# A change to a kernel

A Trainium2 kernel in Tile for eight cores. Each change is traced through the code before it is run; then its result is given, and at the end why.

## The inputs

From the reference program:

~~~python
kernel_name = 'mk_seq_preln_d1_jaxref_r8_76c04f'
_drawn_inputs = setup_float32
def setup_float32(seed: int=0):
    np.random.seed(seed)
    _w = jnp.asarray
    def _L0_attn_setup():
        import jax, jax.numpy as jnp
        import numpy as np
        D_MODEL = 128
        H = 16
        DH = D_MODEL // H
        WIN = 7
        PAD = WIN // 2
        B, L = (2, 512)
        key = jax.random.key(0)
        ks = jax.random.split(key, 12)
        s = lambda k, shape: jax.random.normal(k, shape, dtype=jnp.float32) * 0.02
        return {'x': jax.random.normal(ks[0], (B, L, D_MODEL), dtype=jnp.float32), 'wq': s(ks[1], (D_MODEL, D_MODEL)), 'wk': s(ks[2], (D_MODEL, D_MODEL)), 'wv': s(ks[3], (D_MODEL, D_MODEL)), 'wo': s(ks[4], (D_MODEL, D_MODEL)), 'bo': s(ks[5], (D_MODEL,)), 'cw1': s(ks[6], (H, 32, 1)), 'cb1': s(ks[7], (H, 32)), 'cw2': s(ks[8], (H, 32, 32)), 'cb2': s(ks[9], (H, 32)), 'cw3': s(ks[10], (H, 1, 32)), 'cb3': s(ks[11], (H, 1))}
    _L0_attn_in = _L0_attn_setup()
    def _L0_ffn_setup():
        import jax, jax.numpy as jnp
        import numpy as np
        HIDDEN = 128
        FFN = 512
        NUM_EXPERTS = 8
        TOP_K = 2
        BATCH, SEQ = (2, 256)
        key = jax.random.key(0)
        ks = jax.random.split(key, 6)
        s_h = 1.0 / np.sqrt(HIDDEN)
        s_f = 1.0 / np.sqrt(FFN)
        return {'hidden_states': jax.random.normal(ks[0], (BATCH, SEQ, HIDDEN), jnp.float32), 'gate_w': jax.random.uniform(ks[1], (HIDDEN, NUM_EXPERTS), jnp.float32, -s_h, s_h), 'gate_b': jax.random.uniform(ks[2], (NUM_EXPERTS,), jnp.float32, -s_h, s_h), 'w1': jax.random.uniform(ks[3], (NUM_EXPERTS, HIDDEN, FFN), jnp.float32, -s_h, s_h), 'w3': jax.random.uniform(ks[4], (NUM_EXPERTS, HIDDEN, FFN), jnp.float32, -s_h, s_h), 'w2': jax.random.uniform(ks[5], (NUM_EXPERTS, FFN, HIDDEN), jnp.float32, -s_f, s_f)}
    _L0_ffn_in = _L0_ffn_setup()
    _d = {'L0_attn_x': _L0_attn_in['x'], 'L0_attn_wq': _L0_attn_in['wq'], 'L0_attn_wk': _L0_attn_in['wk'], 'L0_attn_wv': _L0_attn_in['wv'], 'L0_attn_wo': _L0_attn_in['wo'], 'L0_attn_bo': _L0_attn_in['bo'], 'L0_attn_cw1': _L0_attn_in['cw1'], 'L0_attn_cb1': _L0_attn_in['cb1'], 'L0_attn_cw2': _L0_attn_in['cw2'], 'L0_attn_cb2': _L0_attn_in['cb2'], 'L0_attn_cw3': _L0_attn_in['cw3'], 'L0_attn_cb3': _L0_attn_in['cb3'], 'L0_ffn_gate_w': _L0_ffn_in['gate_w'], 'L0_ffn_gate_b': _L0_ffn_in['gate_b'], 'L0_ffn_w1': _L0_ffn_in['w1'], 'L0_ffn_w3': _L0_ffn_in['w3'], 'L0_ffn_w2': _L0_ffn_in['w2']}
    _x0 = _d['L0_attn_x']
    _d['L0_attn_x'] = jax.random.normal(jax.random.fold_in(jax.random.key(0), 1), (4, 1024, 128), dtype=_x0.dtype)
    del _x0
    return _d
def setup_float32(seed=0):
    import zlib
    import numpy as np
    out = dict(_drawn_inputs(seed))
    spreads = {}
    factors = {'L0_attn_wq': 8.0,
     'L0_attn_wk': 8.0,
     'L0_attn_wv': 2.694,
     'L0_attn_cw1': 64.0,
     'L0_attn_cb1': 64.0,
     'L0_attn_cw2': 64.0,
     'L0_attn_cb2': 64.0,
     'L0_attn_cw3': 64.0,
     'L0_ffn_gate_b': 3.245,
     'L0_attn_cb3': 8.0}
    for name, (base, spread) in spreads.items():
        noise = np.random.default_rng([zlib.crc32(name.encode()), seed]).standard_normal(out[name].shape)
        drawn = base * np.exp(spread * noise) if base else spread * noise
        out[name] = jnp.asarray(drawn.astype(out[name].dtype))
    for name, factor in factors.items():
        out[name] = (out[name] * factor).astype(out[name].dtype)
    return out
def setup_inputs():
    return {k: jnp.asarray(v).astype(jnp.bfloat16) for k, v in setup_float32(0).items()}
~~~

## The kernel

This version passes the check below.

~~~python
from concourse import mybir
import concourse.bass as bass
from concourse.ap import AP
from concourse.libnrt import CoreAddress, get_dma_mask_from_physical, logical_to_physical_core_id
F32 = mybir.dt.float32
BF = mybir.dt.bfloat16
U32 = mybir.dt.uint32
ALU = mybir.AluOpType
ACTF = mybir.ActivationFunctionType
AX = mybir.AxisListType
ET = mybir.EngineType
P = 128
D = 128
H = 16
W = 7
T = 512
NE = 8
FF = 512
EPS = 1e-5
def input_shard_spec():
    return {"L0_attn_x": (("core_a", "core_b"), None, None)}
def win(tile_ap, start, n):
    base = tile_ap[:, start:start + n]
    return AP(base.tensor, base.offset, [list(base.ap[0]), [1, W], [1, n]])
def bc(ap, axis, n):
    a = ap.unsqueeze(axis)
    s = list(a.shape)
    s[axis] = n
    return a.to_broadcast(s)
def kernel(tc, ins, outs):
    nc = tc.nc
    out = outs[0]
    I = {k.replace("L0_attn_", "").replace("L0_ffn_", "f_"): v[(slice(None),) * len(v.shape)] for k, v in ins.items()}
    x = I["x"]
    V, S, G, PE, SP = nc.vector, nc.scalar, nc.gpsimd, nc.tensor, nc.sync
    from contextlib import ExitStack
    with ExitStack() as es:
        cst = es.enter_context(tc.sbuf_pool(name="cst", bufs=1))
        wk = es.enter_context(tc.sbuf_pool(name="wk", bufs=2))
        hp = es.enter_context(tc.sbuf_pool(name="hp", bufs=4))
        ps = es.enter_context(tc.tile_pool(name="ps", bufs=1, space=bass.MemoryType.PSUM))
        def sb(shape, dt, name):
            return cst.tile(shape, dt, name=name)
        def bank(b, shape, dt=F32):
            return ps.tile(shape, dt, name="bank%d" % b, tag="bank%d" % b)
        half = SP.partition_id() % 2
        halfv = V.partition_id() % 2
        hmask = sb([6, 2], F32, "hmask")
        V.memset(hmask[:], 1.0)
        G.affine_select(out=hmask[:, 0:1], in_=hmask[:, 0:1], pattern=[[0, 1]], compare_op=ALU.is_ge, fill=0.0, base=-3, channel_multiplier=1)
        G.affine_select(out=hmask[:, 1:2], in_=hmask[:, 1:2], pattern=[[0, 1]], compare_op=ALU.is_ge, fill=0.0, base=2, channel_multiplier=-1)
        xs = sb([P, 2, 2, D], BF, "xs")
        xr = x[0, bass.ds(half * T, T), :].rearrange("(c p j) d -> c p (j d)", p=P, c=2)
        xh = sb([6, D], BF, "xh")
        wn = sb([P, 4, D], BF, "wn")
        cw2s = sb([P, 4, 32], BF, "cw2s")
        cw1s = sb([P, 4], BF, "cw1s")
        cb1s = sb([P, 4], BF, "cb1s")
        cb2s = sb([P, 4], BF, "cb2s")
        cw3s = sb([P, 4], BF, "cw3s")
        cb3s = sb([1, H], BF, "cb3s")
        bob = sb([1, D], BF, "bob")
        gws = sb([P, NE], BF, "gws")
        gbs = sb([1, NE], BF, "gbs")
        w1s = sb([P, NE, FF], BF, "w1s")
        w3s = sb([P, NE, FF], BF, "w3s")
        w2s = sb([P, NE, 4, D], BF, "w2s")
        with nc.allow_non_contiguous_dma(reason="tiny"):
            S.dma_start(out=cw1s[:], in_=I["cw1"].rearrange("(t h) j o -> (h j) (t o)", h=4))
            S.dma_start(out=cb1s[:], in_=I["cb1"].rearrange("(t h) j -> (h j) t", h=4))
            S.dma_start(out=cw2s[:], in_=I["cw2"].rearrange("(t h) j i -> (h j) t i", h=4))
        for i, k in enumerate(("wq", "wk", "wv")):
            S.dma_start(out=wn[:, i], in_=I[k][:, :])
        for c in range(2):
            SP.dma_start(out=xs[:, c].rearrange("p j d -> p (j d)"), in_=xr[c])
        SP.dma_start(out=xh[:], in_=x[0, 509:515, :])
        with nc.allow_non_contiguous_dma(reason="tiny"):
            SP.dma_start(out=cb2s[:], in_=I["cb2"].rearrange("(t h) j -> (h j) t", h=4))
            SP.dma_start(out=cw3s[:], in_=I["cw3"].rearrange("(t h) o i -> (h i) (t o)", h=4))
        SP.dma_start(out=cb3s[:], in_=I["cb3"].rearrange("h o -> o h"))
        SP.dma_start(out=wn[:, 3], in_=I["wo"][:, :])
        for e0, e1 in ((0, 2), (2, 4), (4, 6), (6, 8)):
            SP.dma_start(out=w1s[:, e0:e1], in_=I["f_w1"][e0:e1].rearrange("e d f -> d e f"))
            SP.dma_start(out=w3s[:, e0:e1], in_=I["f_w3"][e0:e1].rearrange("e d f -> d e f"))
            SP.dma_start(out=w2s[:, e0:e1].rearrange("p e c d -> p e (c d)"),
                         in_=I["f_w2"][e0:e1].rearrange("e (p c) d -> p e (c d)", c=4))
        def stats(dst, src, rows=P):
            st = wk.tile([P, 6], F32, name="lnst", bufs=4)
            V.bn_stats(st[:rows], src)
            V.bn_aggr(dst, st[:rows])
        def rstd(mv, n):
            rs = wk.tile([P, n], F32, name="lnrs%d" % n)
            G.tensor_scalar(rs[:], mv[:, :, 1], EPS, 1.0, ALU.add, ALU.mult)
            G.tensor_tensor(rs[:], rs[:], mhalf[:, 0:n], ALU.pow)
            return rs
        B = {}
        def lnapply(dst, src, mv, rs):
            return V.tensor_scalar(dst, src, mv, rs, ALU.subtract, ALU.mult)
        g1 = sb([P, 4, W], F32, "g1")
        h1c = sb([P, 4, W], BF, "h1c")
        g2 = sb([P, 4, W], F32, "g2")
        h2c = sb([P, 4, W], F32, "h2c")
        warm = sb([P, 1], F32, "warm")
        cw3m = sb([P, 4, 4], BF, "cw3m")
        gm = sb([P, W, 4, 4], BF, "gm")
        cmx = sb([P, H], F32, "cmx")
        cz = sb([P, W, H], F32, "cz")
        csum = sb([P, H], F32, "csum")
        conn2 = sb([P, 2, W, H], BF, "conn2")
        wT = sb([P, 4, D], BF, "wT")
        xnT = sb([P, T + 6], BF, "xnT")
        qT = sb([P, T], BF, "qT")
        kT = sb([P, T + 6], BF, "kT")
        vT = sb([P, T + 6], BF, "vT")
        xnh = sb([6, D], BF, "xnh")
        xn1 = [sb([P, 2, D], BF, "xn1%d" % c) for c in range(2)]
        utri = sb([P, P], BF, "utri")
        io8 = sb([P, NE], F32, "io8")
        io1 = sb([P, P, 4], BF, "io1")
        every = sb([P, 8, 2, 2, D], BF, "every")
        cc = es.enter_context(tc.collective(replica_groups=[list(range(8))], shared_outs=[every[:]], sems=2))
        of = out.rearrange("b s d -> (b s) d").rearrange("(r c p j) d -> c p r (j d)", p=P, r=8, c=2)
        def p_xn1(c):
            for j in range(2):
                lnapply(xn1[c][:, j], xs[:, c, j], mv1[:, 2 * c + j, 0:1], B["rs1", c][:, j:j + 1])
        def p_pt(c, b):
            B["p", c] = bank(b, [P, 2, P], BF)
            for j in range(2):
                PE.transpose(B["p", c][:, j], xn1[c][:, j], idb[:])
        def p_xnT(c, eng):
            eng(xnT[:, 3 + c * 256:3 + (c + 1) * 256].rearrange("d (p j) -> d j p", j=2), B["p", c][:])
        def p_mm(i, c, b):
            o, n = (3 + c * 256, 256) if i == 0 else (c * 262, 262 - c * 6)
            B["m", i, c] = bank(b, [P, n])
            PE.matmul(B["m", i, c][:], lhsT=wT[:, i], rhs=xnT[:, o:o + n], start=True, stop=True)
        def p_ev(i, c, eng):
            o, n = (c * 256, 256) if i == 0 else (c * 262, 262 - c * 6)
            eng((qT, kT, vT)[i][:, o:o + n], B["m", i, c][:])
        def pair(shape, dt, name):
            return [sb(shape, dt, "%s%d" % (name, c)) for c in range(2)]
        prod, ee, u2, fw = pair([P, W, 256], BF, "prod"), pair([P, 2, W, H], BF, "ee"), pair([P, 2, 2, W * H], BF, "u2"), pair([P, 2, W, H], BF, "fw")
        mx, z, den = pair([P, 2, H], F32, "mx"), pair([P, 2, W, H], F32, "z"), pair([P, 2, H], F32, "den")
        fwT, prod2 = pair([W * H, 256], BF, "fwT"), pair([P, W, 256], BF, "prod2")
        x2, xn2, xn2T, mv2 = pair([P, 2, D], F32, "x2"), pair([P, 2, D], BF, "xn2"), pair([P, 256], BF, "xn2T"), pair([P, 2, 2], F32, "mv2")
        m8, i8, oh, sel = pair([P, 2, 8], F32, "m8"), pair([P, 2, 8], U32, "i8"), pair([P, 2, 2, NE], BF, "oh"), pair([P, 2, NE], BF, "sel")
        posm, Gt, Ct = pair([P, 2, NE], BF, "posm"), pair([P, 2, 2, P, 4], BF, "Gt"), pair([P, 2, 2, P, 4], BF, "Ct")
        owt = pair([P, 2, 2, NE], F32, "owt")
        dl, th, ww, cw = pair([P, 2], F32, "dl"), pair([P, 2], F32, "th"), pair([P, 2, 2], F32, "ww"), pair([P, 2, NE], BF, "cw")
        xg, ysb, CT, mines = pair([P, NE, P], BF, "xg"), pair([P, NE, P], BF, "ysb"), pair([P, 2, NE, P], BF, "CT"), pair([P, 2, D], BF, "mine")
        def warm_pe(n, b, N=4):
            w_ = bank(b, [P, 4, P])
            for _ in range(n):
                PE.matmul(w_[:, 0:N], lhsT=ones[:], rhs=bc(ones[:], 1, N), start=True, stop=True)
        def s_prod(c, h, eng=V):
            t = c * 256 + h[0]
            n = h[1] - h[0]
            eng.tensor_tensor(prod[c][:, :, h[0]:h[1]], bc(qT[:, t:t + n], 1, W), win(kT, t, n), ALU.mult)
        def s_sc(c, j, b):
            if j == 0:
                B["sc", c] = bank(b, [P, 2, W, H])
            for w in range(W):
                PE.matmul(B["sc", c][:, j, w], lhsT=prod[c][:, w, j * P:(j + 1) * P], rhs=hB[:], start=True, stop=True)
        def s_mx(c):
            V.tensor_reduce(mx[c][:], B["sc", c][:].rearrange("p j w h -> p j h w"), AX.X, ALU.max)
        def s_z(c):
            V.tensor_tensor(z[c][:], B["sc", c][:], bc(mx[c][:], 2, W), ALU.subtract)
        def s_ee(c):
            S.activation(ee[c][:], z[c][:], ACTF.Exp, scale=float(8.0 ** -0.5))
        def s_u2(c):
            V.tensor_tensor(u2[c][:], bc(ee[c][:].rearrange("p j w h -> p j (w h)"), 1, 2), bc(conn2[:].rearrange("p k w h -> p k (w h)"), 2, 2), ALU.mult)
        def s_den(c):
            V.tensor_reduce(den[c][:], u2[c][:, 1].rearrange("p j (w h) -> p j h w", w=W), AX.X, ALU.add)
        def s_rec(c):
            V.reciprocal(den[c][:], den[c][:])
        def s_fw(c):
            V.tensor_tensor(fw[c][:], u2[c][:, 0].rearrange("p j (w h) -> p j w h", w=W), bc(den[c][:], 2, W), ALU.mult)
        def s_pft(c, b):
            B["pft", c] = bank(b, [W * H, 2, P], BF)
            for j in range(2):
                PE.transpose(B["pft", c][:, j], fw[c][:, j].rearrange("p w h -> p (w h)"), idb[:])
        def s_fwT(c):
            S.copy(fwT[c][:], B["pft", c][:].rearrange("q j p -> q (j p)"))
        def s_pa(c, b):
            B["pa", c] = bank(b, [P, 2, D])
            for j in range(2):
                PE.matmul(B["pa", c][:, j], lhsT=idb[:], rhs=xs[:, c, j], start=(j == 0), stop=False, skip_group_check=True)
                PE.matmul(B["pa", c][:, j], lhsT=ones[0:1, :], rhs=bob[:], start=False, stop=False, skip_group_check=True)
        def s_pf(c, g, b):
            B["pf", c, g] = bank(b, [P, 2, 256])
            for w in range(2 * g, min(2 * g + 2, W)):
                PE.matmul(B["pf", c, g][:, w - 2 * g], lhsT=esel[:, w], rhs=fwT[c][:], start=True, stop=True)
        def s_fx(c, g):
            n = min(2, W - 2 * g)
            fx = hp.tile([P, 2, 256], BF, name="fx")
            S.copy(fx[:, 0:n], B["pf", c, g][:, 0:n])
            B["pf", c, g] = fx
        def s_p2(c, g):
            n = min(2, W - 2 * g)
            V.tensor_tensor(prod2[c][:, 2 * g:2 * g + n], B["pf", c, g][:, 0:n], win(vT, c * 256, 256)[:, 2 * g:2 * g + n], ALU.mult)
        def s_proj(c, g, last=False):
            ws = range(2 * g, min(2 * g + 2, W))
            for w in ws:
                for j in range(2):
                    PE.matmul(B["pa", c][:, j], lhsT=prod2[c][:, w].rearrange("d (p j) -> d j p", j=2)[:, j], rhs=wT[:, 3], start=False, stop=(last and w == ws[-1]), skip_group_check=True)
        def s_stats(c):
            sts = [wk.tile([P, 6], F32, name="lnst", bufs=4) for _ in range(2)]
            for j in range(2):
                V.bn_stats(sts[j][:], B["pa", c][:, j])
            for j in range(2):
                V.bn_aggr(mv2[c][:, j], sts[j][:])
        def s_rstd(c):
            B["rs", c] = rstd(mv2[c], 2)
        def s_apply(c):
            for j in range(2):
                lnapply(xn2[c][:, j], B["pa", c][:, j], mv2[c][:, j, 0:1], B["rs", c][:, j:j + 1])
        def s_x2(c):
            S.copy(x2[c][:], B["pa", c][:])
        def s_pt(c, b):
            B["pt", c] = bank(b, [P, 2, P], BF)
            for j in range(2):
                PE.transpose(B["pt", c][:, j], xn2[c][:, j], idb[:])
        def s_xn2T(c):
            S.copy(xn2T[c][:], B["pt", c][:].rearrange("d j p -> d (j p)"))
        def s_pgb(c, b):
            B["pg", c] = bank(b, [P, 2, NE])
            PE.matmul(B["pg", c][:], lhsT=ones[0:1, :], rhs=bc(gbs[:], 1, 2), start=True, stop=False, skip_group_check=True)
        def s_pg(c):
            for j in range(2):
                PE.matmul(B["pg", c][:, j], lhsT=xn2T[c][:, j * P:(j + 1) * P], rhs=gws[:], start=False, stop=True, skip_group_check=True)
        def s_top(c):
            for j in range(2):
                V.max(m8[c][:, j], B["pg", c][:, j])
            for j in range(2):
                V.max_index(i8[c][:, j], m8[c][:, j], B["pg", c][:, j])
        def s_oh(c):
            V.tensor_tensor(oh[c][:], bc(bc(io8[:], 1, 2), 1, 2), bc(i8[c][:, :, 0:2].rearrange("p j k -> p k j"), 3, NE), ALU.is_equal)
        def s_sel(c):
            V.tensor_tensor(sel[c][:], oh[c][:, 0], oh[c][:, 1], ALU.add)
        def s_pp(c, b):
            pp = B["pp", c] = bank(b, [P, 2, NE])
            for l, j, i in ((utri, 0, 0), (ones, 1, 0), (utri, 1, 1)):
                for k in range(2):
                    PE.matmul(pp[:, j], lhsT=l[:], rhs=oh[c][:, k, i], start=(i == 0 and k == 0), stop=(i == j and k == 1))
        def s_posm(c):
            V.tensor_tensor(posm[c][:], B["pp", c][:], sel[c][:], ALU.mult)
        def s_G(c, q):
            V.tensor_tensor(Gt[c][:, q], bc(io1[:], 1, 2), bc(posm[c][:, :, 4 * q:4 * q + 4], 2, P), ALU.is_equal)
        def s_gw(c):
            G.tensor_tensor(dl[c][:], m8[c][:, :, 0], m8[c][:, :, 1], ALU.subtract)
            S.activation(th[c][:], dl[c][:], ACTF.Tanh, scale=0.5)
            G.tensor_scalar(ww[c][:, 0], th[c][:], 0.5, 0.5, ALU.mult, ALU.add)
            G.tensor_scalar(ww[c][:, 1], th[c][:], -0.5, 0.5, ALU.mult, ALU.add)
            G.tensor_tensor(owt[c][:], oh[c][:], bc(ww[c][:], 3, NE), ALU.mult)
            G.tensor_tensor(cw[c][:], owt[c][:, 0], owt[c][:, 1], ALU.add)
        def s_C(c, q):
            for j in range(2):
                G.tensor_tensor(Ct[c][:, q, j], Gt[c][:, q, j], bc(cw[c][:, j, 4 * q:4 * q + 4], 1, P), ALU.mult)
        def s_px(c, q, b):
            B["px", c, q] = bank(b, [P, P, 4])
            for j in range(2):
                PE.matmul(B["px", c, q][:], lhsT=xn2[c][:, j], rhs=Gt[c][:, q, j], start=(j == 0), stop=(j == 1))
        def s_xg(c, q):
            S.copy(xg[c][:, 4 * q:4 * q + 4], B["px", c, q][:].rearrange("d s e -> d e s"))
        def s_pct(c, q, b):
            B["pct", c, q] = bank(b, [P, 2, 4, P], BF)
            for e in range(4):
                for j in range(2):
                    PE.transpose(B["pct", c, q][:, j, e], Ct[c][:, q, j, :, e], idb[:])
        def s_CT(c, q, j, eng=None):
            (eng or S.copy)(CT[c][:, j, 4 * q:4 * q + 4], B["pct", c, q][:, j])
        def m_up(k):
            c, e = k // NE, k % NE
            p1 = B["p1", k] = bank(k % 2, [P, 4, P])
            p3 = B["p3", k] = bank(2 + k % 2, [P, 4, P])
            for f in range(4):
                PE.matmul(p1[:, f], lhsT=w1s[:, e].rearrange("d (p c) -> d c p", c=4)[:, f], rhs=xg[c][:, e], start=True, stop=True)
            for f in range(4):
                PE.matmul(p3[:, f], lhsT=w3s[:, e].rearrange("d (p c) -> d c p", c=4)[:, f], rhs=xg[c][:, e], start=True, stop=True)
        def m_s1(k):
            B["s1", k] = hp.tile([P, 4, P], BF, name="s1")
            S.activation(B["s1", k][:], B["p1", k][:], ACTF.Silu)
        def m_hh(k):
            B["hh", k] = hp.tile([P, 4, P], BF, name="hh")
            V.tensor_tensor(B["hh", k][:], B["s1", k][:], B["p3", k][:], ALU.mult)
        def m_down(k, b):
            c, e = k // NE, k % NE
            if e % 4 == 0:
                B["ys", k // 4] = bank(b, [P, 4, P])
            for f in range(4):
                PE.matmul(B["ys", k // 4][:, e % 4], lhsT=B["hh", k][:, f], rhs=w2s[:, e, f], start=(f == 0), stop=(f == 3))
        def s_ysb(c, e0, e1):
            S.copy(ysb[c][:, e0:e1], B["ys", 2 * c + e0 // 4][:, e0 % 4:(e1 - 1) % 4 + 1])
        def s_yp(c, b):
            B["yp", c] = bank(b, [P, 2, D])
        def s_scat(c, e0, e1):
            for e in range(e0, e1):
                for j in range(2):
                    PE.matmul(B["yp", c][:, j], lhsT=CT[c][:, j, e], rhs=ysb[c][:, e], start=(e == 0 and j == 0), stop=(e == NE - 1), skip_group_check=True)
        def s_mine(c):
            V.tensor_tensor(mines[c][:], B["yp", c][:], x2[c][:], ALU.add)
        ordered = dict(engines={ET.PE, ET.Activation, ET.DVE, ET.Pool})
        def send(c):
            mine = mines[c]
            for arm in tc.SwitchCoreId([ET.Pool, ET.SP], n=128):
                r = arm.logical % 8
                base = arm.logical - r
                dst = logical_to_physical_core_id(base, 0)
                if r == 0:
                    if c == 0:
                        cc.wait_entry_barrier(synchronizes=[every[:]])
                    G.tensor_copy(every[:, 0, c], mine[:])
                    tot = sum(bin(get_dma_mask_from_physical(logical_to_physical_core_id(base + q, 0), dst)).count("1") for q in range(1, 8))
                    cc.wait_inc(cc.sems[c], tot, acquire=[every[:, :, c]])
                    SP.dma_start(out=of[c], in_=every[:, :, c].rearrange("p r j d -> p r (j d)"))
                else:
                    me = logical_to_physical_core_id(arm.logical, 0)
                    pa_ = CoreAddress.from_physical(dst)
                    cc.remote_dma(every[:, r, c], mine[:], remote_sem=cc.sems[c], pid=pa_.pnc, routing_id=pa_.rid,
                                  dma_engine_mask=get_dma_mask_from_physical(me, dst))
        A_, V_ = S.copy, V.tensor_copy
        with tc.manual_schedule(**ordered):
            ones = sb([P, P], BF, "ones")
            V.memset(ones[:], 1.0)
            esel = sb([W * H, W, P], BF, "esel")
            V.memset(esel[:].rearrange("q w d -> q (w d)"), 1.0)
            idb = sb([P, P], BF, "idb")
            G.affine_select(out=idb[:], in_=ones[:], pattern=[[-1, P]], compare_op=ALU.is_equal, fill=0.0, base=0, channel_multiplier=1)
            posi = sb([P, P], mybir.dt.int32, "posi")
            G.iota(posi[:], pattern=[[1, P]], base=0, channel_multiplier=0)
            tl = sb([P, 1], F32, "tl")
            S.activation(tl[:], ones[:, 0:1], ACTF.Gelu)
            mhalf = sb([P, 5], F32, "mhalf")
            V.memset(mhalf[:], -0.5)
            G.affine_select(out=esel[:].rearrange("q w (h d) -> q w h d", d=8), in_=esel[:].rearrange("q w (h d) -> q w h d", d=8),
                            pattern=[[-16, W], [-1, H], [0, 8]], compare_op=ALU.is_equal, fill=0.0, base=0, channel_multiplier=1)
            hB = sb([P, H], BF, "hB")
            G.affine_select(out=hB[:], in_=ones[:, 0:H], pattern=[[-8, H]], compare_op=ALU.is_ge, fill=0.0, base=0, channel_multiplier=1)
            G.affine_select(out=hB[:], in_=hB[:], pattern=[[8, H]], compare_op=ALU.is_ge, fill=0.0, base=7, channel_multiplier=-1)
            m4 = sb([P, 4], BF, "m4")
            pos = sb([P, W], F32, "pos")
            hI = sb([6, 6], BF, "hI")
            bd = sb([P, 4, P], BF, "bd")
            V.memset(bd[:].rearrange("p a b -> p (a b)"), 0.0)
            mv1 = sb([P, 5, 2], F32, "mv1")
            V.memset(mv1[:], 1.0)
            V.tensor_scalar(pos[:], posi[:, 0:W], 1.0 / 6.0, None, ALU.mult)
            V.tensor_scalar(hI[:], idb[0:6, 0:6], hmask[:, bass.ds(halfv, 1)], None, ALU.mult)
            warm_pe(7, 4)
            st1 = [wk.tile([P, 6], F32, name="st1", bufs=5) for _ in range(5)]
            for j in range(2):
                V.bn_stats(st1[j][:], xs[:, 0, j])
            for j in range(2):
                V.bn_aggr(mv1[:, j], st1[j][:])
            B["rs1", 0] = rstd(mv1[:, 0:2], 2)
            for j in range(2):
                V.bn_stats(st1[2 + j][:], xs[:, 1, j])
            V.bn_stats(st1[4][0:6], xh[:])
            for j in range(2):
                V.bn_aggr(mv1[:, 2 + j], st1[2 + j][:])
            V.bn_aggr(mv1[0:6, 4], st1[4][0:6])
            B["rs1", 1] = rstd(mv1[:, 2:5], 3)
            pw = bank(5, [P, 3, D], BF)
            for i in range(3):
                PE.transpose(pw[:, i], wn[:, i], idb[:])
            V.tensor_tensor(g1[:], bc(cw1s[:], 2, W), bc(pos[:], 1, 4), ALU.mult)
            V.tensor_tensor(g1[:], g1[:], bc(cb1s[:], 2, W), ALU.add)
            S.activation(h1c[:], g1[:], ACTF.Gelu)
            p_xn1(0)
            for h in range(4):
                r = slice(32 * h, 32 * h + 32)
                V.transpose(out=bd[r, :, r], in_=cw2s[r, :, :])
            p_pt(0, 2)
            p_xnT(0, A_)
            A_(wT[:, 0:3], pw[:, 0:3])
            pc2 = bank(0, [P, 4, W])
            for t in range(4):
                PE.matmul(pc2[:, t], lhsT=bd[:, t], rhs=h1c[:, t], start=True, stop=True)
            p_xn1(1)
            lnapply(xnh[:], xh[:], mv1[0:6, 4, 0:1], B["rs1", 1][0:6, 2:3])
            V.tensor_tensor(g2[:], pc2[:], bc(cb2s[:], 2, W), ALU.add)
            S.activation(h2c[:], g2[:], ACTF.Gelu)
            G.affine_select(out=m4[:], in_=ones[:, 0:4], pattern=[[-32, 4]], compare_op=ALU.is_ge, fill=0.0, base=0, channel_multiplier=1)
            G.affine_select(out=m4[:], in_=m4[:], pattern=[[32, 4]], compare_op=ALU.is_ge, fill=0.0, base=31, channel_multiplier=-1)
            G.dma_start(out=bob[:], in_=I["bo"].unsqueeze(0))
            G.dma_start(out=gws[:], in_=I["f_gate_w"][:, :])
            G.dma_start(out=gbs[:], in_=I["f_gate_b"].unsqueeze(0))
            p_mm(0, 0, 6)
            p_pt(1, 3)
            pth = bank(0, [P, 6])
            PE.matmul(pth[:], lhsT=xnh[:], rhs=hI[:], start=True, stop=True)
            p_ev(0, 0, A_)
            p_xnT(1, V_)
            V_(xnT[:, 0:3], pth[:, 0:3])
            V_(xnT[:, T + 3:T + 6], pth[:, 3:6])
            S.activation(warm[:], h2c[:, 0, 0:1], ACTF.Exp)
            p_mm(1, 0, 7)
            p_mm(0, 1, 1)
            p_mm(1, 1, 2)
            V.tensor_tensor(cw3m[:], bc(cw3s[:], 2, 4), bc(m4[:], 1, 4), ALU.mult)
            V.tensor_tensor(gm[:], bc(h2c[:].rearrange("p t w -> p w t"), 3, 4), bc(cw3m[:], 1, W), ALU.mult)
            p_ev(1, 0, V_)
            pc3 = bank(5, [P, W, H])
            PE.matmul(pc3[:], lhsT=ones[:], rhs=gm[:].rearrange("p w t h -> p (w t h)"), start=True, stop=False)
            PE.matmul(pc3[:], lhsT=ones[0:1, :], rhs=bc(cb3s[:], 1, W), start=False, stop=True)
            s_prod(0, (0, 128))
            s_sc(0, 0, 4)
            s_prod(0, (128, 256))
            s_sc(0, 1, 4)
            V.tensor_reduce(cmx[:], pc3[:].rearrange("p w h -> p h w"), AX.X, ALU.max)
            V.tensor_tensor(cz[:], pc3[:], bc(cmx[:], 1, W), ALU.subtract)
            S.activation(cz[:], cz[:], ACTF.Exp)
            p_ev(0, 1, A_)
            p_ev(1, 1, A_)
            s_prod(1, (0, 128), G)
            s_prod(1, (128, 256), G)
            p_mm(2, 0, 3)
            p_mm(2, 1, 6)
            pwo = bank(0, [P, D], BF)
            PE.transpose(pwo[:], wn[:, 3], idb[:])
            s_pa(0, 7)
            warm_pe(4, 5)
            s_mx(0)
            s_z(0)
            s_ee(0)
            p_ev(2, 0, A_)
            p_ev(2, 1, A_)
            A_(wT[:, 3], pwo[:])
            V.tensor_reduce(csum[:], cz[:].rearrange("p w h -> p h w"), AX.X, ALU.add)
            V.reciprocal(csum[:], csum[:])
            V.tensor_tensor(cz[:], cz[:], bc(csum[:], 1, W), ALU.mult)
            V_(conn2[:, 0], cz[:])
            V.tensor_scalar(conn2[:, 1], cz[:], 1e-9, None, ALU.add)
            G.affine_select(out=utri[:], in_=ones[:], pattern=[[1, P]], compare_op=ALU.is_ge, fill=0.0, base=0, channel_multiplier=-1)
            G.tensor_copy(io8[:], posi[:, 0:NE])
            G.iota(io1[:], pattern=[[1, P], [0, 4]], base=1, channel_multiplier=0, allow_small_or_imprecise_dtypes=True)
            s_u2(0)
            s_den(0)
            s_rec(0)
            s_fw(0)
            s_pft(0, 5)
            s_fwT(0)
            s_sc(1, 0, 6)
            s_sc(1, 1, 6)
            s_mx(1)
            s_z(1)
            s_ee(1)
            for g, b in enumerate((0, 2, 1, 3)):
                s_pf(0, g, b)
            s_fx(0, 1)
            s_p2(0, 0)
            s_u2(1)
            s_fx(0, 2)
            s_p2(0, 1)
            s_proj(0, 0)
            s_p2(0, 3)
            s_proj(0, 1)
            s_p2(0, 2)
            s_proj(0, 3, False)
            s_proj(0, 2, True)
            S.activation(warm[:], ee[1][:, 0, 0, 0:1], ACTF.Silu)
            s_den(1)
            s_rec(1)
            warm_pe(2, 3)
            s_stats(0)
            s_rstd(0)
            s_fw(1)
            s_pft(1, 4)
            s_fwT(1)
            s_pgb(0, 0)
            s_pa(1, 6)
            s_apply(0)
            s_pt(0, 5)
            s_xn2T(0)
            s_pf(1, 0, 2)
            s_pf(1, 1, 3)
            s_pg(0)
            s_x2(0)
            s_fx(1, 0)
            s_fx(1, 1)
            s_p2(1, 0)
            s_top(0)
            s_pf(1, 2, 2)
            s_pf(1, 3, 3)
            s_oh(0)
            s_pp(0, 1)
            s_fx(1, 2)
            s_fx(1, 3)
            s_sel(0)
            s_proj(1, 0)
            s_p2(1, 1)
            s_posm(0)
            s_G(0, 0)
            s_px(0, 0, 4)
            s_xg(0, 0)
            s_gw(0)
            s_G(0, 1)
            s_p2(1, 2)
            s_p2(1, 3)
            m_up(0)
            s_px(0, 1, 5)
            s_proj(1, 1)
            s_proj(1, 2, False)
            s_proj(1, 3, True)
            m_s1(0)
            s_xg(0, 1)
            m_hh(0)
            for k in range(1, 13):
                m_up(k)
                if k >= 2:
                    m_down(k - 2, (4, 5, 4, 5)[(k - 2) // 4])
                if k == 1:
                    s_stats(1)
                    s_rstd(1)
                    s_C(0, 0)
                    s_C(0, 1)
                if k == 2:
                    s_x2(1)
                    s_apply(1)
                    s_pgb(1, 5)
                    s_pt(1, 7)
                if k == 3:
                    s_xn2T(1)
                    s_pg(1)
                if k == 4:
                    s_top(1)
                    s_oh(1)
                    s_pp(1, 7)
                if k == 5:
                    s_sel(1)
                    s_posm(1)
                    s_gw(1)
                    s_G(1, 0)
                    s_pct(0, 0, 6)
                if k == 6:
                    s_ysb(0, 0, 4)
                    s_CT(0, 0, 0)
                    s_px(1, 0, 7)
                if k == 7:
                    s_CT(0, 0, 1)
                    s_pct(0, 1, 4)
                    s_xg(1, 0)
                    s_G(1, 1)
                    s_C(1, 0)
                    s_C(1, 1)
                if k == 8:
                    s_CT(0, 1, 0)
                    s_px(1, 1, 6)
                if k == 9:
                    s_CT(0, 1, 1)
                    s_xg(1, 1)
                    s_yp(0, 7)
                    s_scat(0, 0, 4)
                if k == 10:
                    s_ysb(0, 4, 8)
                if k == 11:
                    s_scat(0, 4, 8)
                    s_pct(1, 0, 6)
                if k == 12:
                    s_CT(1, 0, 0)
                m_s1(k)
                m_hh(k)
                if k == 12:
                    s_mine(0)
        send(0)
        with tc.manual_schedule(**ordered):
            for k in range(13, 18):
                if k < 16:
                    m_up(k)
                m_down(k - 2, (4, 5, 4, 5)[(k - 2) // 4])
                if k == 13:
                    s_CT(1, 0, 1)
                    s_pct(1, 1, 7)
                if k == 14:
                    s_CT(1, 1, 0)
                if k == 15:
                    s_ysb(1, 0, 4)
                    s_yp(1, 6)
                if k < 16:
                    m_s1(k)
                    m_hh(k)
                if k == 15:
                    s_CT(1, 1, 1)
                if k == 16:
                    s_scat(1, 0, 4)
                    s_ysb(1, 4, 6)
            s_scat(1, 4, 6)
            s_ysb(1, 6, 8)
            s_scat(1, 6, 8)
            s_mine(1)
        send(1)
~~~

## The check

Each version is built for the chip and then run in the instruction-level simulator with its race detector on. The run must end, and the outputs must be finite and agree with the reference within bounds. A version can fail by a data race, a semaphore race, a deadlock, NaN or inf, wrong values, a read of memory that it has not written, or a refusal by the build. The simulator fills memory that was never written with NaN and refuses most reads of bytes that still belong to an earlier tile. Tile gives a tile its slot at its first write; tiles of one tag take their slots in the order in which the code first writes them, while other ready work may be reordered; a deadlock over slots is found when the kernel is built.

## Change 1, to the kernel above

~~~diff
--- before.py
+++ after.py
@@ -245,9 +245,11 @@
             V.tensor_tensor(posm[c][:], B["pp", c][:], sel[c][:], ALU.mult)
         def s_G(c, q):
             V.tensor_tensor(Gt[c][:, q], bc(io1[:], 1, 2), bc(posm[c][:, :, 4 * q:4 * q + 4], 2, P), ALU.is_equal)
-        def s_gw(c):
+        def s_dl(c):
             G.tensor_tensor(dl[c][:], m8[c][:, :, 0], m8[c][:, :, 1], ALU.subtract)
+        def s_th(c):
             S.activation(th[c][:], dl[c][:], ACTF.Tanh, scale=0.5)
+        def s_cw(c):
             G.tensor_scalar(ww[c][:, 0], th[c][:], 0.5, 0.5, ALU.mult, ALU.add)
             G.tensor_scalar(ww[c][:, 1], th[c][:], -0.5, 0.5, ALU.mult, ALU.add)
             G.tensor_tensor(owt[c][:], oh[c][:], bc(ww[c][:], 3, NE), ALU.mult)
@@ -345,7 +347,7 @@
             V.memset(mv1[:], 1.0)
             V.tensor_scalar(pos[:], posi[:, 0:W], 1.0 / 6.0, None, ALU.mult)
             V.tensor_scalar(hI[:], idb[0:6, 0:6], hmask[:, bass.ds(halfv, 1)], None, ALU.mult)
-            warm_pe(7, 4)
+            warm_pe(9, 4)
             st1 = [wk.tile([P, 6], F32, name="st1", bufs=5) for _ in range(5)]
             for j in range(2):
                 V.bn_stats(st1[j][:], xs[:, 0, j])
@@ -358,20 +360,21 @@
             for j in range(2):
                 V.bn_aggr(mv1[:, 2 + j], st1[2 + j][:])
             V.bn_aggr(mv1[0:6, 4], st1[4][0:6])
-            B["rs1", 1] = rstd(mv1[:, 2:5], 3)
-            pw = bank(5, [P, 3, D], BF)
-            for i in range(3):
-                PE.transpose(pw[:, i], wn[:, i], idb[:])
             V.tensor_tensor(g1[:], bc(cw1s[:], 2, W), bc(pos[:], 1, 4), ALU.mult)
             V.tensor_tensor(g1[:], g1[:], bc(cb1s[:], 2, W), ALU.add)
             S.activation(h1c[:], g1[:], ACTF.Gelu)
+            B["rs1", 1] = rstd(mv1[:, 2:5], 3)
+            pw = bank(5, [P, 3, D], BF)
+            for i in range(2):
+                PE.transpose(pw[:, i], wn[:, i], idb[:])
+            A_(wT[:, 0:2], pw[:, 0:2])
+            warm_pe(2, 4)
             p_xn1(0)
             for h in range(4):
                 r = slice(32 * h, 32 * h + 32)
                 V.transpose(out=bd[r, :, r], in_=cw2s[r, :, :])
             p_pt(0, 2)
             p_xnT(0, A_)
-            A_(wT[:, 0:3], pw[:, 0:3])
             pc2 = bank(0, [P, 4, W])
             for t in range(4):
                 PE.matmul(pc2[:, t], lhsT=bd[:, t], rhs=h1c[:, t], start=True, stop=True)
@@ -384,10 +387,11 @@
             G.dma_start(out=bob[:], in_=I["bo"].unsqueeze(0))
             G.dma_start(out=gws[:], in_=I["f_gate_w"][:, :])
             G.dma_start(out=gbs[:], in_=I["f_gate_b"].unsqueeze(0))
-            p_mm(0, 0, 6)
             p_pt(1, 3)
             pth = bank(0, [P, 6])
             PE.matmul(pth[:], lhsT=xnh[:], rhs=hI[:], start=True, stop=True)
+            p_mm(0, 0, 6)
+            warm_pe(1, 4)
             p_ev(0, 0, A_)
             p_xnT(1, V_)
             V_(xnT[:, 0:3], pth[:, 0:3])
@@ -399,37 +403,36 @@
             V.tensor_tensor(cw3m[:], bc(cw3s[:], 2, 4), bc(m4[:], 1, 4), ALU.mult)
             V.tensor_tensor(gm[:], bc(h2c[:].rearrange("p t w -> p w t"), 3, 4), bc(cw3m[:], 1, W), ALU.mult)
             p_ev(1, 0, V_)
+            pwo = bank(0, [P, 2, D], BF)
+            for i in range(2):
+                PE.transpose(pwo[:, i], wn[:, 2 + i], idb[:])
+            p_ev(0, 1, A_)
+            p_ev(1, 1, A_)
+            A_(wT[:, 2:4], pwo[:])
             pc3 = bank(5, [P, W, H])
             PE.matmul(pc3[:], lhsT=ones[:], rhs=gm[:].rearrange("p w t h -> p (w t h)"), start=True, stop=False)
             PE.matmul(pc3[:], lhsT=ones[0:1, :], rhs=bc(cb3s[:], 1, W), start=False, stop=True)
+            warm_pe(2, 3)
             s_prod(0, (0, 128))
             s_sc(0, 0, 4)
             s_prod(0, (128, 256))
             s_sc(0, 1, 4)
             V.tensor_reduce(cmx[:], pc3[:].rearrange("p w h -> p h w"), AX.X, ALU.max)
             V.tensor_tensor(cz[:], pc3[:], bc(cmx[:], 1, W), ALU.subtract)
-            S.activation(cz[:], cz[:], ACTF.Exp)
-            p_ev(0, 1, A_)
-            p_ev(1, 1, A_)
+            S.activation(conn2[:, 0], cz[:], ACTF.Exp)
             s_prod(1, (0, 128), G)
             s_prod(1, (128, 256), G)
             p_mm(2, 0, 3)
             p_mm(2, 1, 6)
-            pwo = bank(0, [P, D], BF)
-            PE.transpose(pwo[:], wn[:, 3], idb[:])
             s_pa(0, 7)
-            warm_pe(4, 5)
+            warm_pe(7, 5)
             s_mx(0)
             s_z(0)
             s_ee(0)
             p_ev(2, 0, A_)
             p_ev(2, 1, A_)
-            A_(wT[:, 3], pwo[:])
-            V.tensor_reduce(csum[:], cz[:].rearrange("p w h -> p h w"), AX.X, ALU.add)
-            V.reciprocal(csum[:], csum[:])
-            V.tensor_tensor(cz[:], cz[:], bc(csum[:], 1, W), ALU.mult)
-            V_(conn2[:, 0], cz[:])
-            V.tensor_scalar(conn2[:, 1], cz[:], 1e-9, None, ALU.add)
+            V.tensor_reduce(csum[:], conn2[:, 0].rearrange("p w h -> p h w"), AX.X, ALU.add)
+            V.scalar_tensor_tensor(conn2[:, 1], bc(csum[:], 1, W), 1e-9, conn2[:, 0], ALU.mult, ALU.add)
             G.affine_select(out=utri[:], in_=ones[:], pattern=[[1, P]], compare_op=ALU.is_ge, fill=0.0, base=0, channel_multiplier=-1)
             G.tensor_copy(io8[:], posi[:, 0:NE])
             G.iota(io1[:], pattern=[[1, P], [0, 4]], base=1, channel_multiplier=0, allow_small_or_imprecise_dtypes=True)
@@ -437,10 +440,10 @@
             s_den(0)
             s_rec(0)
             s_fw(0)
+            s_sc(1, 0, 6)
+            s_sc(1, 1, 6)
             s_pft(0, 5)
             s_fwT(0)
-            s_sc(1, 0, 6)
-            s_sc(1, 1, 6)
             s_mx(1)
             s_z(1)
             s_ee(1)
@@ -460,7 +463,7 @@
             S.activation(warm[:], ee[1][:, 0, 0, 0:1], ACTF.Silu)
             s_den(1)
             s_rec(1)
-            warm_pe(2, 3)
+            warm_pe(3, 3)
             s_stats(0)
             s_rstd(0)
             s_fw(1)
@@ -468,44 +471,52 @@
             s_fwT(1)
             s_pgb(0, 0)
             s_pa(1, 6)
+            warm_pe(2, 3)
+            s_pf(1, 0, 2)
             s_apply(0)
             s_pt(0, 5)
+            s_fx(1, 0)
             s_xn2T(0)
-            s_pf(1, 0, 2)
             s_pf(1, 1, 3)
             s_pg(0)
+            s_p2(1, 0)
+            s_fx(1, 1)
             s_x2(0)
-            s_fx(1, 0)
-            s_fx(1, 1)
-            s_p2(1, 0)
             s_top(0)
+            s_oh(0)
             s_pf(1, 2, 2)
+            s_proj(1, 0)
+            s_pp(0, 1)
+            s_sel(0)
             s_pf(1, 3, 3)
-            s_oh(0)
-            s_pp(0, 1)
             s_fx(1, 2)
             s_fx(1, 3)
-            s_sel(0)
-            s_proj(1, 0)
-            s_p2(1, 1)
+            warm_pe(2, 4)
             s_posm(0)
             s_G(0, 0)
             s_px(0, 0, 4)
             s_xg(0, 0)
-            s_gw(0)
+            s_dl(0)
             s_G(0, 1)
+            s_px(0, 1, 5)
+            s_p2(1, 1)
             s_p2(1, 2)
             s_p2(1, 3)
+            s_proj(1, 1)
             m_up(0)
-            s_px(0, 1, 5)
-            s_proj(1, 1)
             s_proj(1, 2, False)
             s_proj(1, 3, True)
             m_s1(0)
             s_xg(0, 1)
+            s_th(0)
+            s_cw(0)
             m_hh(0)
             for k in range(1, 13):
                 m_up(k)
+                if k == 7:
+                    s_px(1, 0, 7)
+                if k == 8:
+                    s_pct(0, 1, 4)
                 if k >= 2:
                     m_down(k - 2, (4, 5, 4, 5)[(k - 2) // 4])
                 if k == 1:
@@ -513,78 +524,77 @@
                     s_rstd(1)
                     s_C(0, 0)
                     s_C(0, 1)
+                    s_pgb(1, 5)
                 if k == 2:
                     s_x2(1)
                     s_apply(1)
-                    s_pgb(1, 5)
+                if k == 3:
                     s_pt(1, 7)
-                if k == 3:
+                if k == 4:
                     s_xn2T(1)
                     s_pg(1)
-                if k == 4:
+                if k == 5:
                     s_top(1)
                     s_oh(1)
+                    s_dl(1)
+                    s_pct(0, 0, 6)
                     s_pp(1, 7)
-                if k == 5:
+                if k == 6:
+                    s_CT(0, 0, 0)
                     s_sel(1)
                     s_posm(1)
-                    s_gw(1)
                     s_G(1, 0)
-                    s_pct(0, 0, 6)
-                if k == 6:
-                    s_ysb(0, 0, 4)
-                    s_CT(0, 0, 0)
-                    s_px(1, 0, 7)
                 if k == 7:
                     s_CT(0, 0, 1)
-                    s_pct(0, 1, 4)
-                    s_xg(1, 0)
+                    s_ysb(0, 0, 4)
                     s_G(1, 1)
+                if k == 8:
+                    s_px(1, 1, 6)
+                if k == 9:
+                    s_th(1)
+                    s_cw(1)
                     s_C(1, 0)
                     s_C(1, 1)
-                if k == 8:
                     s_CT(0, 1, 0)
-                    s_px(1, 1, 6)
-                if k == 9:
-                    s_CT(0, 1, 1)
-                    s_xg(1, 1)
                     s_yp(0, 7)
                     s_scat(0, 0, 4)
                 if k == 10:
+                    s_CT(0, 1, 1)
+                if k == 11:
+                    s_xg(1, 1)
                     s_ysb(0, 4, 8)
-                if k == 11:
                     s_scat(0, 4, 8)
+                if k == 12:
+                    s_mine(0)
                     s_pct(1, 0, 6)
-                if k == 12:
-                    s_CT(1, 0, 0)
                 m_s1(k)
                 m_hh(k)
-                if k == 12:
-                    s_mine(0)
+                if k == 7:
+                    s_xg(1, 0)
         send(0)
         with tc.manual_schedule(**ordered):
-            for k in range(13, 18):
-                if k < 16:
-                    m_up(k)
+            for k in range(13, 16):
+                m_up(k)
                 m_down(k - 2, (4, 5, 4, 5)[(k - 2) // 4])
                 if k == 13:
-                    s_CT(1, 0, 1)
+                    s_CT(1, 0, 0)
                     s_pct(1, 1, 7)
                 if k == 14:
+                    s_CT(1, 0, 1)
+                if k == 15:
                     s_CT(1, 1, 0)
-                if k == 15:
+                m_s1(k)
+                m_hh(k)
+                if k == 13:
                     s_ysb(1, 0, 4)
-                    s_yp(1, 6)
-                if k < 16:
-                    m_s1(k)
-                    m_hh(k)
-                if k == 15:
-                    s_CT(1, 1, 1)
-                if k == 16:
-                    s_scat(1, 0, 4)
-                    s_ysb(1, 4, 6)
-            s_scat(1, 4, 6)
-            s_ysb(1, 6, 8)
-            s_scat(1, 6, 8)
+            s_yp(1, 6)
+            s_scat(1, 0, 4)
+            m_down(14, 5)
+            s_CT(1, 1, 1)
+            s_ysb(1, 4, 7)
+            m_down(15, 5)
+            s_scat(1, 4, 7)
+            s_ysb(1, 7, 8)
+            s_scat(1, 7, 8)
             s_mine(1)
         send(1)
~~~

### Trace

1. The hunks, in order.
   - `s_gw` is split into `s_dl` (Pool), `s_th` (ACT) and `s_cw` (Pool).
   - `warm_pe` counts change, and new calls use banks 3 and 4.
   - `pw` (bank 5) gets two transposes, copied to `wT[:, 0:2]`.
   - `p_mm(0, 0, 6)` moves after `pth`.
   - `pwo` (bank 0) becomes `[P, 2, D]` and carries `wn[:, 2:4]` to `wT[:, 2:4]`.
   - `p_ev(0,1)` and `p_ev(1,1)` move up.
   - Exp writes `conn2[:, 0]` directly, and a `scalar_tensor_tensor` writes `conn2[:, 1]`.
   - `s_sc(1,*)` goes before `s_pft(0, 5)`.
   - The chunk 1 `pf`/`fx`/`p2` calls and the routing calls are reordered.
   - In the loop, `pgb`, `pt`, `pg`, `top`, `pp`, `px`, `pct`, `CT`, `ysb` and `xg` move between trips, and `mine` moves within k=12 (banks 4 to 7).
   - The tail loop stops at 15, with `m_down(14)` and `m_down(15)` written out.

2. `s_gw` split. `s_dl(0)` reads `m8[0]`, written by `s_top(0)` earlier. `s_th(0)` then `s_cw(0)` come before `s_C(0, 0)` at k=1. For chunk 1: `s_top(1)`, `s_oh(1)` and `s_dl(1)` at k=5, `s_th(1)`, `s_cw(1)` and then `s_C(1,*)` at k=9. All operands are SBUF, and the Pool operations are those of the old `s_gw`.

3. Weights. Is any slice of `wT` read before it is written? Slices 0 and 1 are written before `p_mm(0,0)` and `p_mm(1,0)`. Slice 2 is first read by `p_mm(2, 0, 3)`, after `A_(wT[:, 2:4], pwo[:])`. Slice 3 is first read by `s_proj(0, 0)`, later still. `pw[:, 2]` is never written, but the copy takes only `pw[:, 0:2]`. `pwo[:, i]` holds `wn[:, 2 + i]`, so the indices 2 and 3 match. Bank 0 before it held `pth`, read by the two `V_` copies to `xnT` above.

4. Connection softmax. Does dropping the normalisation change the values? Before, slice 0 was e/s and slice 1 was e/s + 1e-9. Now slice 0 is e and slice 1 is `csum*1e-9 + e`. Both are s times the old ones. `s_fw` divides `u2[:, 0]` by the sum of `u2[:, 1]`, so s cancels. The largest `ee` per head is 1, and slice 1 is at least s·1e-9 > 0, so the reciprocal stays finite. Rounding is to bf16 in both versions, and `csum` is F32. The operands of the new DVE instruction are `[P, W, H]` in SBUF: `bc(csum[:], 1, W)`, `conn2[:, 0]` and the output `conn2[:, 1]`. Values are unchanged up to rounding.

5. Early banks.
   - Bank 3: `p_pt(1, 3)` is read by `p_xnT(1, V_)` before `warm_pe(2, 3)`, and then comes `p_mm(2, 0, 3)`.
   - Bank 5: `pw`, then `pc3` (read for `cmx` and `cz`), then `warm_pe(7, 5)`, then `pft(0)`.
   - Bank 6: `p_mm(2, 1, 6)` is read by `p_ev(2, 1)` before `s_sc(1, 0, 6)`. `s_mx(1)` and `s_z(1)` read that before `s_pa(1, 6)`.
   - Bank 4: `sc(0)`, then `pft(1)` (read by `s_fwT(1)`), then `warm_pe(2, 4)`, then `px(0,0)`.
   - In chunk 1, `s_fx(1, 0)` precedes `s_pf(1, 2, 2)` and `s_fx(1, 1)` precedes `s_pf(1, 3, 3)`.
   - `fx` tiles: six over 4 slots; the fifth takes that of `fx(0,1)`, which `s_p2(0, 1)` has read.

   Each reader stands before the next owner.

6. Loop, banks 5, 6 and 7.
   - Bank 5: `px(0,1)` is read by `s_xg(0, 1)`. `pgb(1)` follows at k=1, `pg(1)` at k=4 and `top(1)` at k=5. `m_down(4)` opens `ys 1` at k=6, and `s_ysb(0, 4, 8)` reads it at k=11, after `m_down(7)` at k=9. `m_down(12)` takes the bank at k=14.
   - Bank 6: `pa(1)` is last read at k=2. `pct(0,0)` at k=5 is read at 6 and 7, `px(1,1)` at k=8 is read at 11, and `pct(1,0)` at k=12 is read at 13 and 14. Then comes `yp(1)`.
   - Bank 7: `pt(1)` k=3, read k=4; `pp(1)` k=5, read k=6; `px(1,0)` k=7, read at the end of k=7; `yp(0)` k=9, read by `s_mine(0)` k=12; `pct(1,1)` k=13.
   - `xg`: `m_up(8)` needs `xg(1,0)` (k=7) and `m_up(12)` needs `xg(1,1)` (k=11). Both precede their reader.

7. Loop, bank 4. `ys 0` is written at k=2 to 5 and read by `s_ysb(0, 0, 4)` at k=7. `pct(0,1)` is written at the start of k=8. Its readers are `s_CT(0, 1, 0)` at k=9 and `s_CT(0, 1, 1)` at k=10. But `m_down(8, 4)` first writes `ys 2` at k=10, above that last reader in the code. Does PE wait on something that waits on PE? PE stands at `m_down(8)` until ACT has done `s_CT(0, 1, 1)`. ACT has before it k=9's `s_th(1)`, `s_CT(0, 1, 0)` and `m_s1(9)`. `s_th(1)` needs Pool's `s_dl(1)` from k=5. `m_s1(9)` needs `m_up(9)`, already issued on PE, and an `s1` slot freed by `m_hh(5)`. `s_CT(0, 1, 1)` itself needs only the k=8 transposes. None of these needs PE work beyond `m_down(8)`, so there is no cycle. The slot is given at the first write, which waits for `s_CT(0, 1, 1)`, so the older tile stays valid for its reader.

8. Scatter. `s_scat(0, 0, 4)` at k=9 reads `CT(0,0,*)` (k=6, 7) and `ysb` (k=7). `s_scat(0, 4, 8)` at k=11 reads `CT(0,1,*)` (k=9, 10) and `ysb` from the same trip, just above.

9. Tail. Are all `m_down` calls kept? k=13, 14 and 15 run 11, 12 and 13; 14 and 15 follow. `s_ysb(1, 0, 4)` comes after `m_down(11)`. `s_ysb(1, 4, 7)` reads `ys 3` slices 0:3, done by `m_down(14)`. `m_down(15)` then starts slice 3 of the same bank; the Trainium skill's PSUM page says a starting matmul clears bits, not data, so nothing finished is lost. `s_ysb(1, 7, 8)` reads 3:4. Could PE collide with that ACT read? Both touch one tile, and Tile serialises same-bank accesses of two engines within a tensor. `CT(1,1,1)` precedes `s_scat(1, 4, 7)`. Experts 0:4, 4:7 and 7:8 cover all eight.

10. Across cores, `send` and its semaphore waits are untouched, and `mines[c]` is still finished before each call. SBUF allocations do not grow.

11. Weighing. No read lacks a writer, no index is off, and the algebra holds. The riskiest place is bank 4 at k=10, closed by `s_CT(0, 1, 1)` depending only on the k=8 `s_pct(0, 1, 4)` and on ACT work that PE has already fed. A remaining doubt is a build refusal or a slot deadlock there. The forecast is a pass.

Verdict before the run: it passes the check (chance of passing: 84 in 100).

### Result

The version passed the check.

## Why change 1 passed

A near version read memory that it had not written, or went out of bounds:

~~~text
concourse.bass_interp.WorkerFailure: Worker process crashed during simulation: 1 (exit code 1), 2 (exit code 1), 3 (exit code 1), 4 (exit code 1), 5 (exit code 1), 6 (exit code 1), 7 (exit code 1), 8 (exit code 1)
Worker 1 raised RuntimeError: Attempt to read data for sbuf tensor xg1_231 (id: 96) accessed memory that's uninitialized
(The other workers' errors are in this exception's `raised`, and on stderr.)
~~~

From that version to this one:

~~~diff
--- before.py
+++ after.py
@@ -550,5 +550,4 @@
                     s_G(1, 1)
                 if k == 8:
-                    s_xg(1, 0)
                     s_px(1, 1, 6)
                 if k == 9:
@@ -571,4 +570,6 @@
                 m_s1(k)
                 m_hh(k)
+                if k == 7:
+                    s_xg(1, 0)
         send(0)
         with tc.manual_schedule(**ordered):
~~~

The gathered activations of chunk 1 are the place where the near version broke. `s_px(1, 0, 7)` writes bank 7 in trip 7, and `s_xg(1, 0)` copies it into `xg[1][:, 0:4]`. The first reader is `m_up(8)`: `c, e = k // NE, k % NE` gives c = 1, e = 0, so it reads `xg[c][:, e]`. It opens trip 8, because `m_up(k)` is the loop's first line. The added `if k == 7:` / `s_xg(1, 0)` after `m_hh(k)` puts the write at the end of trip 7, one trip boundary ahead of that read.

The near version differs only there: its `s_xg(1, 0)` stood under `if k == 8:`, below `m_up(8)`. Tile derives dependencies from the accesses in the order the code makes them, so a read written above its writer waits for nothing. The message names the read: uninitialized data of `xg1_231`, the chunk 1 tile. The message gives only the tile, but only `m_up` reads `xg`, and of its reads of the chunk 1 tile only that of `m_up(8)` stood above its writer there.

The other half is also safe: `s_xg(1, 1)` at k == 11 precedes `m_up(12)`. The kernel before the change had `s_xg(1, 0)` in trip 7 as well.

On a chip. No chip run of this version is shown, and a pass in the simulator leaves that open.

The trace in hindsight. Step 6 decided the case: it set `xg(1,0)` at k=7 against `m_up(8)`, which is the very order the near version broke, and `xg(1,1)` at k=11 against `m_up(12)`, which the near version kept. Step 11 named a different place as riskiest, bank 4 at k=10, where `m_down(8)` stands above `s_CT(0, 1, 1)`; the pass settles that open doubt, as the build found no slot deadlock. It also settles the doubt about a build refusal. No step rested on left-out lines.

To carry over. When a copy that fills an SBUF tile moves between trips of a software-pipelined loop, compute from the index arithmetic the first trip that reads it, and check that the write stands above that read in code order, including calls at the top of the trip.
